# Hand-synchronised three-layer GNN message passing plus windowed segment-softmax attention over destination-sorted edges, with both residual layernorms

A Trainium2 kernel in raw Bass, reviewed for correctness before it was run.

## The reference

~~~python
import numpy as np
import jax
import jax.numpy as jnp
def _softmax(x, axis=-1):
    return jax.nn.softmax(x, axis=axis)
def _gelu(x):
    return jax.nn.gelu(x, approximate=True)
def _silu(x):
    return jax.nn.silu(x)
def _sigmoid(x):
    return jax.nn.sigmoid(x)
def _layernorm(x, axis=-1, eps=1e-05):
    m = jnp.mean(x, axis=axis, keepdims=True)
    v = jnp.var(x, axis=axis, keepdims=True)
    return (x - m) / jnp.sqrt(v + eps)
def _scatter_add(tgt, idx, src, axis=0):
    return tgt.at[idx].add(src)
def _segment_sum(src, seg, n):
    return jax.ops.segment_sum(src, seg, n)
kernel_name = 'mk_gnn_resnorm_d2_gnn_r8_f2a292'
def setup_inputs(seed: int=0):
    np.random.seed(seed)
    _w = jnp.asarray
    def _rec_inputs():
        import jax
        import jax.numpy as jnp
        _gk = jax.random.key(seed)
        x = -0.000202 + 1 * jax.random.normal(jax.random.fold_in(_gk, 1), (6250, 128), jnp.float32)
        src = jax.random.randint(jax.random.fold_in(_gk, 2), (200000,), 0, 6250, jnp.int32)
        dst = jax.random.randint(jax.random.fold_in(_gk, 3), (200000,), 0, 6250, jnp.int32)
        _o = jnp.argsort(dst, stable=True)
        src = src[_o]
        dst = dst[_o]
        edge_attr_16 = 0.000254156 + 0.999948 * jax.random.normal(jax.random.fold_in(_gk, 12), (200000, 16), jnp.float32)
        return (x, src, dst, edge_attr_16)
    x, src, dst, edge_attr_16 = _rec_inputs()
    def _L0_gnn_setup():
        import jax, jax.numpy as jnp
        import numpy as np
        N_NODES = 6250
        N_EDGES = 100000
        HIDDEN = 128
        EDGE_FEAT = 16
        N_LAYERS = 3
        key = jax.random.key(seed)
        ks = jax.random.split(key, 8)
        s1 = 1.0 / np.sqrt(HIDDEN + EDGE_FEAT)
        s2 = 1.0 / np.sqrt(HIDDEN)
        return {'x': jax.random.normal(ks[0], (N_NODES, HIDDEN), jnp.float32), 'edge_index': jax.random.randint(ks[1], (2, N_EDGES), 0, N_NODES, jnp.int32), 'edge_attr': jax.random.normal(ks[2], (N_EDGES, EDGE_FEAT), jnp.float32), 'W1': jax.random.normal(ks[3], (N_LAYERS, HIDDEN + EDGE_FEAT, HIDDEN), jnp.float32) * s1, 'b1': jnp.zeros((N_LAYERS, HIDDEN), jnp.float32), 'W2': jax.random.normal(ks[4], (N_LAYERS, HIDDEN, HIDDEN), jnp.float32) * s2, 'b2': jnp.zeros((N_LAYERS, HIDDEN), jnp.float32), 'Wself': jax.random.normal(ks[5], (N_LAYERS, HIDDEN, HIDDEN), jnp.float32) * s2, 'bself': jnp.zeros((N_LAYERS, HIDDEN), jnp.float32)}
    _L0_gnn_all = _L0_gnn_setup()
    _L0_gnn_in = {k: v for k, v in _L0_gnn_all.items() if k in ('W1', 'b1', 'W2', 'b2', 'Wself', 'bself')}
    del _L0_gnn_all
    def _L1_gnn_setup():
        import jax, jax.numpy as jnp
        import numpy as np
        N_NODES = 6250
        N_EDGES = 100000
        DIM = 128
        key = jax.random.key(seed)
        ks = jax.random.split(key, 8)
        scale = 1.0 / np.sqrt(DIM)
        z = jax.random.normal(ks[0], (N_NODES, DIM), dtype=jnp.float32)
        Wq = jax.random.normal(ks[1], (DIM, DIM), dtype=jnp.float32) * scale
        Wk = jax.random.normal(ks[2], (DIM, DIM), dtype=jnp.float32) * scale
        Wv = jax.random.normal(ks[3], (DIM, DIM), dtype=jnp.float32) * scale
        bq = jnp.zeros((DIM,), dtype=jnp.float32)
        bk = jnp.zeros((DIM,), dtype=jnp.float32)
        bv = jnp.zeros((DIM,), dtype=jnp.float32)
        src = jax.random.randint(ks[4], (N_EDGES,), 0, N_NODES, dtype=jnp.int32)
        dst = jax.random.randint(ks[5], (N_EDGES,), 0, N_NODES, dtype=jnp.int32)
        return {'z': z, 'Wq': Wq, 'bq': bq, 'Wk': Wk, 'bk': bk, 'Wv': Wv, 'bv': bv, 'src': src, 'dst': dst}
    _L1_gnn_all = _L1_gnn_setup()
    _L1_gnn_in = {k: v for k, v in _L1_gnn_all.items() if k in ('Wq', 'bq', 'Wk', 'bk', 'Wv', 'bv')}
    del _L1_gnn_all
    return {'x': x, 'src': src, 'dst': dst, 'edge_attr_16': edge_attr_16, 'L0_gnn_W1': _L0_gnn_in['W1'], 'L0_gnn_b1': _L0_gnn_in['b1'], 'L0_gnn_W2': _L0_gnn_in['W2'], 'L0_gnn_b2': _L0_gnn_in['b2'], 'L0_gnn_Wself': _L0_gnn_in['Wself'], 'L0_gnn_bself': _L0_gnn_in['bself'], 'L1_gnn_Wq': _L1_gnn_in['Wq'], 'L1_gnn_bq': _L1_gnn_in['bq'], 'L1_gnn_Wk': _L1_gnn_in['Wk'], 'L1_gnn_bk': _L1_gnn_in['bk'], 'L1_gnn_Wv': _L1_gnn_in['Wv'], 'L1_gnn_bv': _L1_gnn_in['bv']}
def reference(x, src, dst, edge_attr_16, L0_gnn_W1, L0_gnn_b1, L0_gnn_W2, L0_gnn_b2, L0_gnn_Wself, L0_gnn_bself, L1_gnn_Wq, L1_gnn_bq, L1_gnn_Wk, L1_gnn_bk, L1_gnn_Wv, L1_gnn_bv):
    import jax
    import jax.numpy as jnp
    def _L0_gnn_ref(x, edge_index, edge_attr, W1, b1, W2, b2, Wself, bself):
        import jax, jax.numpy as jnp
        import numpy as np
        N_NODES = 6250
        N_EDGES = 100000
        HIDDEN = 128
        EDGE_FEAT = 16
        N_LAYERS = 3
        src = edge_index[0]
        dst = edge_index[1]
        n = x.shape[0]
        ones = jnp.ones((src.shape[0], 1), x.dtype)
        cnt = jax.ops.segment_sum(ones, dst, num_segments=n)
        denom = jnp.maximum(cnt, 1.0)
        for l in range(W1.shape[0]):
            msg_in = jnp.concatenate([x[src], edge_attr], axis=1)
            h = jax.nn.relu(msg_in @ W1[l] + b1[l]) @ W2[l] + b2[l]
            aggr = jax.ops.segment_sum(h, dst, num_segments=n) / denom
            x = x @ Wself[l] + bself[l] + aggr
        return x
    def _L1_gnn_ref(z, Wq, bq, Wk, bk, Wv, bv, src, dst):
        import jax, jax.numpy as jnp
        import numpy as np
        N_NODES = 6250
        N_EDGES = 100000
        DIM = 128
        tau = 1.0 / np.sqrt(z.shape[-1] * 1.0)
        n = z.shape[0]
        q = z @ Wq + bq
        k = z @ Wk + bk
        v = z @ Wv + bv
        e = jnp.einsum('ed,ed->e', k[src], q[dst]) * jnp.asarray(tau, z.dtype)
        m = jax.ops.segment_max(e, dst, num_segments=n)
        m = jnp.where(jnp.isfinite(m), m, jnp.zeros_like(m))
        ex = jnp.exp(e - m[dst])
        denom = jax.ops.segment_sum(ex, dst, num_segments=n)
        num = jax.ops.segment_sum(ex[:, None] * v[src], dst, num_segments=n)
        h = num / jnp.where(denom > 0, denom, jnp.ones_like(denom))[:, None]
        return h
    edge_index = jnp.stack([src, dst])
    x = _layernorm(x + _L0_gnn_ref(x, edge_index, edge_attr_16, L0_gnn_W1, L0_gnn_b1, L0_gnn_W2, L0_gnn_b2, L0_gnn_Wself, L0_gnn_bself), axis=-1)
    x = _layernorm(x + _L1_gnn_ref(x, L1_gnn_Wq, L1_gnn_bq, L1_gnn_Wk, L1_gnn_bk, L1_gnn_Wv, L1_gnn_bv, src, dst), axis=-1)
    return x
_drawn_inputs = setup_inputs
def setup_inputs(seed=0):
    import zlib
    import numpy as np
    out = dict(_drawn_inputs(seed))
    spreads = {'L0_gnn_b1': (0.0, 0.1),
     'L0_gnn_b2': (0.0, 0.1),
     'L0_gnn_bself': (0.0, 0.1),
     'L1_gnn_bq': (0.0, 0.563),
     'L1_gnn_bk': (0.0, 0.8),
     'L1_gnn_bv': (0.0, 0.1)}
    factors = {}
    for name, (base, spread) in spreads.items():
        noise = np.random.default_rng([zlib.crc32(name.encode()), seed]).standard_normal(out[name].shape)
        drawn = base * np.exp(spread * noise) if base else spread * noise
        out[name] = jnp.asarray(drawn.astype(out[name].dtype))
    for name, factor in factors.items():
        out[name] = (out[name] * factor).astype(out[name].dtype)
    return out
~~~

## The kernel

A first version; none has passed the check yet.

The kernel runs the whole two-block graph network on one core, with explicit semaphores and engine-level loops. Sorted edges are cut into 392 groups of 512. Each group's destinations fall in a 32-node window starting at the group minimum, so segment sums become one-hot matmuls into that window. Edge inputs are gathered by indirect DMA through four slots, and W2 is applied after averaging. Attention keeps a running maximum, denominator and numerator per node and rescales the window for each group.

~~~python
from contextlib import ExitStack
import concourse.bass as bass
from concourse import mybir
P = 128
N_NODES, N_EDGES, D, DE, N_LAYERS = 6250, 200000, 128, 16, 3
TILES = 4
GROUP = P * TILES
SLOTS = 4
ROWS = 98
ROUNDS = 4
GROUPS = ROWS * ROUNDS
WIN = 32
CHUNK = 512
CHUNKS = 13
NODES = CHUNK * CHUNKS
NTILES = -(-N_NODES // P)
LAST_ROWS = N_NODES - (NTILES - 1) * P
PAD_DST = N_NODES
EPS = 1e-5
TAU = float(D) ** -0.5
MASKED = -1e30
NO_MAX = -1e20
fp32 = mybir.dt.float32
i32 = mybir.dt.int32
ALU = mybir.AluOpType
ACT = mybir.ActivationFunctionType
AX = mybir.AxisListType
def gnn_attention(nc, x, src, dst, edge_attr, W1, b1, W2, b2, Wself, bself, Wq, bq, Wk, bk, Wv, bv, out):
    ctx = ExitStack()
    with ctx:
        def sb(name, shape, dt=fp32):
            return ctx.enter_context(nc.sbuf_tensor(name, shape, dt))
        def ps(name, shape, dt=fp32):
            return ctx.enter_context(nc.psum_tensor(name, shape, dt))
        def sem(name):
            return ctx.enter_context(nc.semaphore(name))
        gather_rows = nc.dram_tensor("gather_rows", (NODES, D), fp32, kind="Internal").ap()
        kv_rows = nc.dram_tensor("kv_rows", (NODES, 2 * D), fp32, kind="Internal").ap()
        z_rows = nc.dram_tensor("z_rows", (NODES, D), fp32, kind="Internal").ap()
        base_dram = nc.dram_tensor("base_dram", (ROUNDS, ROWS), i32, kind="Internal").ap()
        nodeT = sb("nodeT", [P, NODES])
        acc = sb("acc", [P, 2, NODES])
        maxB = sb("maxB", [P, NODES])
        iotaN = sb("iotaN", [P, NODES])
        dstT = sb("dstT", [P, GROUPS, TILES])
        srcT = sb("srcT", [P, GROUPS, TILES], i32)
        base_row = sb("base_row", [1, GROUPS], i32)
        ident = sb("ident", [P, P])
        ones = sb("ones", [P, P])
        w1x = sb("w1x", [P, D])
        w1e = sb("w1e", [TILES * DE, TILES, D])
        w2 = sb("w2", [P, D])
        wself = sb("wself", [P, D])
        b1_row = sb("b1_row", [1, D])
        b2_row = sb("b2_row", [1, D])
        bself_col = sb("bself_col", [P, 1])
        wq = sb("wq", [P, D])
        wkv = sb("wkv", [P, 2 * D])
        bkv_row = sb("bkv_row", [1, 2 * D])
        bq_col = sb("bq_col", [P, 1])
        idx = [sb(f"idx{s}", [P, TILES], i32) for s in range(SLOTS)]
        attr = sb("attr", [P, SLOTS, TILES * DE])
        attrT = sb("attrT", [TILES * DE, SLOTS, P])
        onehot = sb("onehot", [P, 2, TILES, WIN])
        work = sb("work", [P, SLOTS * TILES * 2 * D])
        msg = work[:, 0:SLOTS * TILES * D].rearrange("p (s j f) -> p s j f", s=SLOTS, j=TILES)
        kv = work[:, :].rearrange("p (s j f) -> p s j f", s=SLOTS, j=TILES)
        natural = work[0:ROWS, 0:ROUNDS * GROUP].rearrange("p (r e) -> p r e", r=ROUNDS)
        natural_i = work[0:ROWS, ROUNDS * GROUP:2 * ROUNDS * GROUP].bitcast(i32).rearrange("p (r e) -> p r e", r=ROUNDS)
        keysT = sb("keysT", [P, 2, TILES * P])
        score = sb("score", [P, 2, TILES, WIN])
        diag = sb("diag", [P, P])
        gmax = sb("gmax", [P, 1])
        group_max = sb("group_max", [P, WIN])
        new_max = sb("new_max", [P, WIN])
        decay = sb("decay", [P, WIN])
        rows_in = sb("rows_in", [P, 2, D])
        stage = sb("stage", [P, CHUNK])
        stage2 = sb("stage2", [P, CHUNK])
        ind = sb("ind", [P, CHUNK])
        x_stage = sb("x_stage", [P, CHUNK])
        outside = sb("outside", [P, TILES, WIN])
        group_den = sb("group_den", [P, WIN])
        tau_bq = sb("tau_bq", [P, 1])
        rows_out = sb("rows_out", [P, TILES, D])
        z_out = sb("z_out", [P, D])
        zT = sb("zT", [P, P])
        stats = sb("stats", [P, 6])
        mv = sb("mv", [P, 2])
        std = sb("std", [P, 1])
        rstd = sb("rstd", [P, 1])
        base_i = sb("base_i", [ROWS, ROUNDS], i32)
        eps_col = sb("eps_col", [P, 1])
        zero_col = sb("zero_col", [P, 1])
        psA = ps("psA", [P, 512])
        psB = ps("psB", [P, 512])
        psC = ps("psC", [P, 512])
        psD = ps("psD", [P, 512])
        psE = ps("psE", [P, 512])
        psF = ps("psF", [P, 512])
        psG = ps("psG", [P, 512])
        psH = ps("psH", [P, 512])
        s_w = sem("s_w")
        s_layer_w = sem("s_layer_w")
        s_const = sem("s_const")
        s_attr = [sem(f"s_attr{s}") for s in range(SLOTS)]
        s_gather = [sem(f"s_gather{s}") for s in range(SLOTS)]
        s_idx = sem("s_idx")
        s_pool = sem("s_pool")
        s_slot_free = sem("s_slot_free")
        s_attrT = sem("s_attrT")
        s_attrT_sb = sem("s_attrT_sb")
        s_edge_term = sem("s_edge_term")
        s_pre = sem("s_pre")
        s_relu = sem("s_relu")
        s_onehot = sem("s_onehot")
        s_scatter = sem("s_scatter")
        s_node = {}
        def seq(name):
            if name not in s_node:
                s_node[name] = sem("prep_" + name)
            return s_node[name]
        s_diag = sem("s_diag")
        s_h = sem("s_h")
        s_hT = sem("s_hT")
        s_keysT = sem("s_keysT")
        s_keysT_ps = sem("s_keysT_ps")
        s_kv_ps = sem("s_kv_ps")
        s_kv_sb = sem("s_kv_sb")
        s_kv_st = sem("s_kv_st")
        s_masked = sem("s_masked")
        s_maxB_ps = sem("s_maxB_ps")
        s_mean = sem("s_mean")
        s_mix = sem("s_mix")
        s_nw = sem("s_nw")
        s_o = sem("s_o")
        s_out = sem("s_out")
        s_probs = sem("s_probs")
        s_q_ps = sem("s_q_ps")
        s_rows_ps = sem("s_rows_ps")
        s_rows_sb = sem("s_rows_sb")
        s_rows_st = sem("s_rows_st")
        s_scoreT = sem("s_scoreT")
        s_score_ps = sem("s_score_ps")
        s_shifted = sem("s_shifted")
        s_std = sem("s_std")
        s_var = sem("s_var")
        s_x3 = sem("s_x3")
        s_x_in = sem("s_x_in")
        s_x_ps = sem("s_x_ps")
        s_x_sb = sem("s_x_sb")
        s_xs = sem("s_xs")
        s_z = sem("s_z")
        s_zT = sem("s_zT")
        s_zT_ps = sem("s_zT_ps")
        s_z_in = sem("s_z_in")
        s_z_st = sem("s_z_st")
        s_tau_bq = sem("s_tau_bq")
        s_tick = sem("s_tick")
        def hold(engine, semaphore, value):
            engine.wait_ge(semaphore, value)
            engine.sem_inc(s_tick, 1)
        class Chain:
            def __init__(self, engine, semaphore, before):
                self.engine, self.semaphore, self.count = engine, semaphore, before
            def link(self, instruction, held=False):
                instruction.then_inc(self.semaphore, 1)
                self.count = self.count + 1
                self.engine.wait_ge(self.semaphore, self.count)
                if held:
                    self.engine.sem_inc(s_tick, 1)
        s_node_chain, s_z_chain, s_attn_chain, s_out_chain = sem("s_node_chain"), sem("s_z_chain"), sem("s_attn_chain"), sem("s_out_chain")
        s_load, s_ld2 = sem("s_load"), sem("s_ld2")
        s_nat, s_tp, s_tc = sem("s_nat"), sem("s_tp"), sem("s_tc")
        s_v = sem("s_v")
        psX = [psA, psB]
        FULL = N_EDGES // GROUP - 3 * ROWS
        REST = N_EDGES % GROUP
        with nc.Block() as block:
            @block.sync
            def _(sp):
                for n, table in enumerate((dst, src)):
                    if n:
                        sp.wait_ge(s_nat, 5)
                    else:
                        sp.wait_ge(s_nat, 1)
                    for r in range(ROUNDS - 1):
                        sp.dma_start(natural_i[:, r, :], table[r * ROWS * GROUP:(r + 1) * ROWS * GROUP]
                                     .rearrange("(p e) -> p e", e=GROUP)).then_inc(s_load, 16)
                    o = (ROUNDS - 1) * ROWS * GROUP
                    sp.dma_start(natural_i[0:FULL, 3, :], table[o:o + FULL * GROUP].rearrange("(p e) -> p e", e=GROUP)).then_inc(s_load, 16)
                    sp.dma_start(natural_i[FULL:FULL + 1, 3, 0:REST], table[o + FULL * GROUP:N_EDGES].rearrange("(p e) -> p e", p=1)).then_inc(s_load, 16)
                sp.wait_ge(s_nat, 3)
                with nc.allow_non_contiguous_dma(reason="392 numbers, once"):
                    sp.dma_start(base_dram.rearrange("r p -> p r"), base_i[:, :]).then_inc(s_ld2, 16)
                sp.wait_ge(s_ld2, 16)
                sp.dma_start(base_row[:, :], base_dram.rearrange("(a r) p -> a (r p)", a=1)).then_inc(s_ld2, 16)
                sp.wait_ge(s_ld2, 32)
            @block.scalar
            def _(act):
                act.dma_start(wq[:, :], Wq).then_inc(s_w, 16)
                act.dma_start(wkv[:, 0:D], Wk).then_inc(s_w, 16)
                act.dma_start(wkv[:, D:2 * D], Wv).then_inc(s_w, 16)
                act.dma_start(bkv_row[:, 0:D], bk.rearrange("(a f) -> a f", a=1)).then_inc(s_w, 16)
                act.dma_start(bkv_row[:, D:2 * D], bv.rearrange("(a f) -> a f", a=1)).then_inc(s_w, 16)
                act.dma_start(bq_col[:, :], bq.rearrange("(p a) -> p a", a=1)).then_inc(s_w, 16)
                act.wait_ge(s_w, 96)
            @block.gpsimd
            def _(pool):
                pool.memset(ident[:, :], 0.0).then_inc(s_const, 1)
                pool.memset(ones[:, :], 1.0)
                pool.wait_ge(s_const, 1)
                pool.affine_select(out=ident[:, :], in_=ident[:, :], compare_op=ALU.not_equal, fill=1.0, base=0,
                                   pattern=[[-1, P]], channel_multiplier=1).then_inc(s_const, 1)
                pool.iota(iotaN[:, :], pattern=[[1, NODES]], base=0, channel_multiplier=0,
                          allow_small_or_imprecise_dtypes=True).then_inc(s_const, 1)
                pool.memset(w1e[:, :, :], 0.0)
                pool.memset(attr[:, :, :], 0.0).then_inc(s_const, 1)
            @block.vector
            def _(dve):
                dve.sem_inc(s_slot_free, SLOTS)
                nc.vector.memset(eps_col[:, :], EPS)
                nc.vector.memset(zero_col[:, :], 0.0)
                nc.vector.memset(nodeT[:, :], 0.0)
                nc.vector.memset(acc[:, :, :], 0.0)
                nc.vector.memset(natural_i[:, 3, :], PAD_DST).then_inc(s_nat, 1)
                dve.wait_ge(s_load, 80)
                nc.vector.tensor_copy(natural[:, :, :], natural_i[:, :, :]).then_inc(s_nat, 1)
                dve.wait_ge(s_nat, 2)
                nc.vector.tensor_reduce(base_i[:, :], natural[:, :, :], AX.X, ALU.min).then_inc(s_nat, 1)
                for n in range(2):
                    for t in range(16):
                        r, j = t // 4, t % 4
                        dve.wait_ge(s_tp, 16 * n + t + 1)
                        table = srcT if n else dstT
                        nc.vector.tensor_copy(table[:, r * ROWS:(r + 1) * ROWS, j], psX[t % 2][:, 0:ROWS]).then_inc(s_tc, 1)
                    if n == 0:
                        nc.vector.memset(natural_i[:, 3, :], 0).then_inc(s_nat, 1)
                        dve.wait_ge(s_nat, 4)
                        dve.wait_ge(s_tp, 16)
                        dve.sem_inc(s_nat, 1)
                        dve.wait_ge(s_load, 160)
                        nc.vector.tensor_copy(natural[:, :, :], natural_i[:, :, :]).then_inc(s_nat, 1)
            @block.tensor
            def _(pe):
                pe.wait_ge(s_const, 2)
                for n in range(2):
                    pe.wait_ge(s_nat, 6 if n else 2)
                    for t in range(16):
                        r, j = t // 4, t % 4
                        if 16 * n + t >= 2:
                            pe.wait_ge(s_tc, 16 * n + t - 1)
                        nc.tensor.transpose(psX[t % 2][:, 0:ROWS], natural[:, r, j:GROUP:TILES], ident[0:ROWS, 0:ROWS]).then_inc(s_tp, 1)
        s_wl = sem("s_wl")
        with nc.Block() as block:
            @block.sync
            def _(sp):
                sp.dma_start(w1x[:, :], W1[0, 0:D, :]).then_inc(s_wl, 16)
                sp.dma_start(b1_row[:, :], b1[0:1, :]).then_inc(s_wl, 16)
                s = seq("x_in")
                def load(t, rows):
                    sp.wait_ge(seq("xT_ps"), t)
                    sp.dma_start(rows_in[0:rows, 0, :], x[bass.ds(t * P, rows), :]).then_inc(s, 16)
                sp.dma_start(rows_in[:, 0, :], x[0:P, :]).then_inc(s, 16)
                with sp.Fori(1, NTILES - 1) as t:
                    load(t, P)
                load(NTILES - 1, LAST_ROWS)
            @block.tensor
            def _(pe):
                pe.wait_ge(s_wl, 32)
                def tile(t, rows):
                    pe.wait_ge(seq("x_in"), (t + 1) * 16)
                    nc.tensor.transpose(psA[:, 0:rows], rows_in[0:rows, 0, :], ident[0:rows, 0:rows]).then_inc(seq("xT_ps"), 1)
                    pe.wait_ge(s_v, t + 1)
                    nc.tensor.matmul(psB[0:rows, 0:D], stage[:, 0:rows], w1x[:, :], start=True, stop=False)
                    nc.tensor.matmul(psB[0:rows, 0:D], ones[0:1, 0:rows], b1_row[:, :], start=False, stop=True).then_inc(seq("row0_ps"), 1)
                with pe.Fori(0, NTILES - 1) as t:
                    tile(t, P)
                tile(NTILES - 1, LAST_ROWS)
            @block.vector
            def _(dve):
                def tile(t, rows):
                    dve.wait_ge(seq("xT_ps"), t + 1)
                    nc.vector.tensor_copy(stage[:, 0:rows], psA[:, 0:rows])
                    nc.vector.tensor_copy(nodeT[:, bass.ds(t * P, rows)], psA[:, 0:rows]).then_inc(s_v, 1)
                    dve.wait_ge(seq("row0_ps"), t + 1)
                    nc.vector.tensor_copy(rows_out[0:rows, 0, :], psB[0:rows, 0:D]).then_inc(seq("row0_sb"), 1)
                    dve.wait_ge(seq("row0_st"), (t + 1) * 16)
                with dve.Fori(0, NTILES - 1) as t:
                    tile(t, P)
                tile(NTILES - 1, LAST_ROWS)
            @block.scalar
            def _(act):
                def tile(t, rows):
                    act.wait_ge(seq("row0_sb"), t + 1)
                    act.dma_start(gather_rows[bass.ds(t * P, rows), :], rows_out[0:rows, 0, :]).then_inc(seq("row0_st"), 16)
                with act.Fori(0, NTILES - 1) as t:
                    tile(t, P)
                tile(NTILES - 1, LAST_ROWS)
                act.wait_ge(seq("row0_st"), NTILES * 16)
        ITERS = GROUPS // SLOTS
        with nc.Fori(0, N_LAYERS) as layer:
            with nc.Block() as block:
                @block.sync
                def _(sp):
                    for j in range(TILES):
                        sp.dma_start(w1e[DE * j:DE * (j + 1), j, :], W1[bass.ds(layer, 1), D:D + DE, :].rearrange("a k f -> (a k) f")).then_inc(s_layer_w, 16)
                    def load(g, u, start, edges=GROUP):
                        sp.wait_ge(s_slot_free, layer * GROUPS + g + 1)
                        sp.dma_start(attr[0:edges // TILES, u, :],
                                     edge_attr[bass.ds(start, edges), :].rearrange("(p j) k -> p (j k)", j=TILES)).then_inc(s_attr[u], 16)
                    with sp.Fori(0, ITERS - 1) as it:
                        for u in range(SLOTS):
                            load(it * SLOTS + u, u, (it * SLOTS + u) * GROUP)
                    g = GROUPS - SLOTS
                    load(g, 0, g * GROUP)
                    load(g + 1, 1, (g + 1) * GROUP)
                    load(g + 2, 2, (g + 2) * GROUP, REST)
                    load(g + 3, 3, N_EDGES - GROUP)
                    hold(sp, s_layer_w, (layer + 1) * 64)
                @block.gpsimd
                def _(pool):
                    with pool.Fori(0, ITERS) as it:
                        for u in range(SLOTS):
                            n = layer * GROUPS + it * SLOTS + u + 1
                            hold(pool, s_idx, n)
                            for j in range(TILES):
                                nc.gpsimd.indirect_dma_start(msg[:, u, j, :], None, gather_rows[0:N_NODES, :],
                                                             bass.IndirectOffsetOnAxis(ap=idx[u][:, j:j + 1], axis=0)).then_inc(s_gather[u], 16)
                @block.scalar
                def _(act):
                    def copy_idx(g, u):
                        hold(act, s_slot_free, layer * GROUPS + g + 1)
                        nc.scalar.activation(idx[u][:, :], srcT[:, bass.ds(g, 1), :].rearrange("p a j -> p (a j)"), ACT.Copy).then_inc(s_idx, 1)
                    def attr_copy(g, u):
                        act.wait_ge(s_attrT, layer * GROUPS + g + 1)
                        nc.scalar.activation(attrT[:, u, :], (psC, psD)[u % 2][0:TILES * DE, 0:P], ACT.Copy).then_inc(s_attrT_sb, 1)
                    def relu(g, u):
                        act.wait_ge(s_pre, layer * GROUPS + g + 1)
                        nc.scalar.activation(msg[:, u, :, :], msg[:, u, :, :], ACT.Relu).then_inc(s_relu, 1)
                    for u in range(SLOTS - 1):
                        copy_idx(u, u)
                    attr_copy(0, 0)
                    attr_copy(1, 1)
                    with act.Fori(0, ITERS - 1) as it:
                        for u in range(SLOTS):
                            g = it * SLOTS + u
                            attr_copy(g + 2, (u + 2) % SLOTS)
                            relu(g, u)
                            copy_idx(g + SLOTS - 1, (u + SLOTS - 1) % SLOTS)
                    for u in range(SLOTS):
                        g = GROUPS - SLOTS + u
                        if u + 2 < SLOTS:
                            attr_copy(g + 2, u + 2)
                        relu(g, u)
                        if u == 0:
                            copy_idx(g + SLOTS - 1, SLOTS - 1)
                @block.tensor
                def _(pe):
                    def attr_transpose(g, u, it):
                        hold(pe, s_attr[u], (layer * ITERS + it + 1) * 16)
                        nc.tensor.transpose((psC, psD)[u % 2][0:TILES * DE, 0:P], attr[:, u, :], ident[:, :]).then_inc(s_attrT, 1)
                    def edge_term(g, u):
                        pe.wait_ge(s_attrT_sb, layer * GROUPS + g + 1)
                        nc.tensor.matmul((psA, psB)[u % 2][:, :], attrT[:, u, :], w1e[:, :, :].rearrange("p j f -> p (j f)"),
                                         start=True, stop=True).then_inc(s_edge_term, 1)
                    def scatter(g, u):
                        n = layer * GROUPS + g + 1
                        pe.wait_ge(s_onehot, n)
                        for j in range(TILES):
                            nc.tensor.matmul((psE, psF)[u % 2][:, WIN:2 * WIN], ones[:, :], onehot[:, u % 2, j, :], start=(j == 0), stop=(j == TILES - 1))
                        pe.wait_ge(s_relu, n)
                        for j in range(TILES):
                            last = nc.tensor.matmul((psE, psF)[u % 2][:, 0:WIN], msg[:, u, j, :], onehot[:, u % 2, j, :], start=(j == 0), stop=(j == TILES - 1))
                        last.then_inc(s_scatter, 1)
                    pe.wait_ge(s_layer_w, (layer + 1) * 64)
                    attr_transpose(0, 0, 0)
                    attr_transpose(1, 1, 0)
                    edge_term(0, 0)
                    with pe.Fori(0, ITERS - 1) as it:
                        for u in range(SLOTS):
                            g = it * SLOTS + u
                            edge_term(g + 1, (u + 1) % SLOTS)
                            attr_transpose(g + 2, (u + 2) % SLOTS, it + (u + 2) // SLOTS)
                            scatter(g, u)
                    for u in range(SLOTS):
                        g = GROUPS - SLOTS + u
                        if u + 1 < SLOTS:
                            edge_term(g + 1, u + 1)
                        if u + 2 < SLOTS:
                            attr_transpose(g + 2, u + 2, ITERS - 1)
                        scatter(g, u)
                @block.vector
                def _(dve):
                    regs = [nc.vector.alloc_register(f"base{u}") for u in range(SLOTS)]
                    with dve.Fori(0, ITERS) as it:
                        nc.vector.load(regs, base_row[0:1, bass.ds(it * SLOTS, SLOTS)])
                        bases = [nc.vector.snap(r, min_val=0, max_val=PAD_DST) for r in regs]
                        def make_onehot(u):
                            nc.vector.tensor_tensor(onehot[:, u % 2, :, :],
                                                    iotaN[:, bass.ds(bases[u], WIN)].unsqueeze(1).to_broadcast([P, TILES, WIN]),
                                                    dstT[:, bass.ds(it * SLOTS + u, 1), :].rearrange("p a j -> p j a").to_broadcast([P, TILES, WIN]),
                                                    ALU.is_equal).then_inc(s_onehot, 1)
                        make_onehot(0)
                        for u in range(SLOTS):
                            n = layer * GROUPS + it * SLOTS + u + 1
                            dve.wait_ge(s_gather[u], (layer * ITERS + it + 1) * 64)
                            dve.wait_ge(s_edge_term, n)
                            m = msg[:, u, :, :].rearrange("p j f -> p (j f)")
                            nc.vector.tensor_tensor(m, (psA, psB)[u % 2][:, :], m, ALU.add).then_inc(s_pre, 1)
                            if u + 1 < SLOTS:
                                make_onehot(u + 1)
                            dve.wait_ge(s_scatter, n)
                            a = acc[:, :, bass.ds(bases[u], WIN)]
                            nc.vector.tensor_tensor(a, a, (psE, psF)[u % 2][:, 0:2 * WIN].rearrange("p (c w) -> p c w", c=2),
                                                    ALU.add).then_inc(s_slot_free, 1)
            with nc.Block() as block:
                @block.sync
                def _(sp):
                    sp.dma_start(w2[:, :], W2[bass.ds(layer, 1), :, :].rearrange("a k f -> (a k) f")).then_inc(s_nw, 16)
                    sp.dma_start(wself[:, :], Wself[bass.ds(layer, 1), :, :].rearrange("a k f -> (a k) f")).then_inc(s_nw, 16)
                    sp.dma_start(b2_row[:, :], b2[bass.ds(layer, 1), :]).then_inc(s_nw, 16)
                    sp.dma_start(bself_col[:, :], bself[bass.ds(layer, 1), :].rearrange("a (p b) -> (a p) b", b=1)).then_inc(s_nw, 16)
                    nxt = (layer + 1) % N_LAYERS
                    sp.dma_start(w1x[:, :], W1[bass.ds(nxt, 1), 0:D, :].rearrange("a k f -> (a k) f")).then_inc(s_nw, 16)
                    sp.dma_start(b1_row[:, :], b1[bass.ds(nxt, 1), :]).then_inc(s_nw, 16)
                    hold(sp, s_nw, (layer + 1) * 96)
                    with sp.Fori(0, CHUNKS) as c:
                        sp.wait_ge(s_rows_sb, layer * CHUNKS + c + 1)
                        sp.dma_start(gather_rows[bass.ds(c * CHUNK, CHUNK), :].rearrange("(s p) f -> p s f", p=P), rows_out[:, :, :]).then_inc(s_rows_st, 16)
                    hold(sp, s_rows_st, (layer + 1) * CHUNKS * 16)
                @block.vector
                def _(dve):
                    with dve.Fori(0, CHUNKS) as c:
                        n = layer * CHUNKS + c + 1
                        total, count = acc[:, 0, bass.ds(c * CHUNK, CHUNK)], acc[:, 1, bass.ds(c * CHUNK, CHUNK)]
                        chain = Chain(dve, s_node_chain, (n - 1) * 2)
                        chain.link(nc.vector.tensor_scalar(stage2[:, :], count, 1.0, None, ALU.max))
                        chain.link(nc.vector.reciprocal(stage2[:, :], stage2[:, :]))
                        nc.vector.tensor_tensor(ind[:, :], count, stage2[:, :], ALU.mult)
                        nc.vector.tensor_tensor(stage[:, :], total, stage2[:, :], ALU.mult).then_inc(s_mean, 1)
                        dve.wait_ge(s_rows_ps, n)
                        nc.vector.tensor_copy(rows_out[:, :, :], psB[:, :].rearrange("p (s f) -> p s f", s=TILES)).then_inc(s_rows_sb, 1)
                        nc.vector.tensor_copy(acc[:, :, bass.ds(c * CHUNK, CHUNK)], zero_col[:, :].unsqueeze(1).to_broadcast([P, 2, CHUNK]))
                        hold(dve, s_rows_st, n * 16)
                @block.tensor
                def _(pe):
                    hold(pe, s_nw, (layer + 1) * 96)
                    with pe.Fori(0, CHUNKS) as c:
                        n = layer * CHUNKS + c + 1
                        pe.wait_ge(s_mean, n)
                        nc.tensor.matmul(psA[:, :], w2[:, :], stage[:, :], start=True, stop=False)
                        nc.tensor.matmul(psA[:, :], b2_row[:, :], ind[0:1, :], start=False, stop=False)
                        nc.tensor.matmul(psA[:, :], wself[:, :], nodeT[:, bass.ds(c * CHUNK, CHUNK)], start=False, stop=True).then_inc(s_x_ps, 1)
                        pe.wait_ge(s_x_sb, n)
                        for s in range(TILES):
                            nc.tensor.matmul(psB[:, s * D:(s + 1) * D], x_stage[:, s * P:(s + 1) * P], w1x[:, :], start=True, stop=False)
                            last = nc.tensor.matmul(psB[:, s * D:(s + 1) * D], ones[0:1, :], b1_row[:, :], start=False, stop=True)
                        last.then_inc(s_rows_ps, 1)
                @block.scalar
                def _(act):
                    hold(act, s_nw, (layer + 1) * 96)
                    with act.Fori(0, CHUNKS) as c:
                        hold(act, s_x_ps, layer * CHUNKS + c + 1)
                        nc.scalar.activation(nodeT[:, bass.ds(c * CHUNK, CHUNK)], psA[:, :], ACT.Identity, bias=bself_col[:, :])
                        nc.scalar.activation(x_stage[:, :], psA[:, :], ACT.Identity, bias=bself_col[:, :]).then_inc(s_x_sb, 1)
        def layernorm(dve, chain, n, y, result, signal):
            chain.link(nc.vector.bn_stats(stats[:, :], y), held=True)
            nc.vector.bn_aggr(mv[:, :], stats[:, :]).then_inc(s_var, 1)
            dve.wait_ge(s_std, n)
            chain.link(nc.vector.reciprocal(rstd[:, :], std[:, :]))
            nc.vector.tensor_scalar(result, y, mv[:, 0:1], rstd[:, :], ALU.subtract, ALU.mult).then_inc(signal, 1)
        def root(act, n):
            act.wait_ge(s_var, n)
            nc.scalar.activation(std[:, :], mv[:, 1:2], ACT.Sqrt, bias=eps_col[:, :]).then_inc(s_std, 1)
        with nc.Block() as block:
            @block.sync
            def _(sp):
                def tile(t, rows):
                    sp.dma_start(rows_in[0:rows, 0, :], x[bass.ds(t * P, rows), :]).then_inc(s_x_in, 16)
                    sp.wait_ge(s_z, t + 1)
                    sp.dma_start(z_rows[bass.ds(t * P, P), :], z_out[:, :]).then_inc(s_z_st, 16)
                    sp.wait_ge(s_kv_sb, t + 1)
                    sp.dma_start(kv_rows[bass.ds(t * P, P), :], rows_out[:, 0:2, :].rearrange("p a f -> p (a f)")).then_inc(s_kv_st, 16)
                with sp.Fori(0, NTILES - 1) as t:
                    tile(t, P)
                tile(NTILES - 1, LAST_ROWS)
                sp.wait_ge(s_z_st, NTILES * 16)
                sp.wait_ge(s_kv_st, NTILES * 16)
            @block.scalar
            def _(act):
                nc.scalar.mul(tau_bq[:, :], bq_col[:, :], TAU).then_inc(s_tau_bq, 1)
                act.wait_ge(s_tau_bq, 1)
                with act.Fori(0, NTILES) as t:
                    nc.scalar.activation(x_stage[:, 0:P], nodeT[:, bass.ds(t * P, P)], ACT.Copy).then_inc(s_xs, 1)
                    root(act, t + 1)
                    act.wait_ge(s_zT_ps, t + 1)
                    nc.scalar.activation(zT[:, :], psC[:, 0:P], ACT.Copy).then_inc(s_zT, 1)
                    hold(act, s_q_ps, t + 1)
                    nc.scalar.activation(nodeT[:, bass.ds(t * P, P)], psD[:, 0:P], ACT.Identity, bias=tau_bq[:, :], scale=TAU)
            @block.tensor
            def _(pe):
                with pe.Fori(0, NTILES) as t:
                    pe.wait_ge(s_xs, t + 1)
                    nc.tensor.transpose(psA[:, 0:P], x_stage[:, 0:P], ident[:, :]).then_inc(s_x3, 1)
                    pe.wait_ge(s_z, t + 1)
                    nc.tensor.transpose(psC[:, 0:P], z_out[:, :], ident[:, :]).then_inc(s_zT_ps, 1)
                    pe.wait_ge(s_zT, t + 1)
                    nc.tensor.matmul(psD[:, 0:P], wq[:, :], zT[:, :], start=True, stop=True).then_inc(s_q_ps, 1)
                    nc.tensor.matmul(psB[:, 0:2 * D], zT[:, :], wkv[:, :], start=True, stop=False)
                    nc.tensor.matmul(psB[:, 0:2 * D], ones[0:1, :], bkv_row[:, :], start=False, stop=True).then_inc(s_kv_ps, 1)
            @block.vector
            def _(dve):
                nc.vector.memset(maxB[:, :], NO_MAX)
                with dve.Fori(0, NTILES) as t:
                    dve.wait_ge(s_x_in, (t + 1) * 16)
                    dve.wait_ge(s_x3, t + 1)
                    chain = Chain(dve, s_z_chain, t * 3)
                    chain.link(nc.vector.tensor_tensor(rows_out[:, 3, :], psA[:, 0:P], rows_in[:, 0, :], ALU.add))
                    layernorm(dve, chain, t + 1, rows_out[:, 3, :], z_out[:, :], s_z)
                    dve.wait_ge(s_kv_ps, t + 1)
                    nc.vector.tensor_copy(rows_out[:, 0:2, :].rearrange("p a f -> p (a f)"), psB[:, 0:2 * D]).then_inc(s_kv_sb, 1)
                    dve.wait_ge(s_kv_st, (t + 1) * 16)
                    hold(dve, s_z_st, (t + 1) * 16)
        with nc.Block() as block:
            @block.gpsimd
            def _(pool):
                with pool.Fori(0, ITERS) as it:
                    for u in range(SLOTS):
                        hold(pool, s_idx, N_LAYERS * GROUPS + it * SLOTS + u + 1)
                        for j in range(TILES):
                            nc.gpsimd.indirect_dma_start(kv[:, u, j, :], None, kv_rows[0:N_NODES, :],
                                                         bass.IndirectOffsetOnAxis(ap=idx[u][:, j:j + 1], axis=0)).then_inc(s_gather[u], 16)
            @block.scalar
            def _(act):
                def copy_idx(g, u):
                    hold(act, s_slot_free, N_LAYERS * GROUPS + g + 1)
                    nc.scalar.activation(idx[u][:, :], srcT[:, bass.ds(g, 1), :].rearrange("p a j -> p (a j)"), ACT.Copy).then_inc(s_idx, 1)
                def group(g, u):
                    act.wait_ge(s_keysT_ps, g + 1)
                    nc.scalar.activation(keysT[:, 0, :], psA[:, :], ACT.Copy).then_inc(s_keysT, 1)
                    act.wait_ge(s_shifted, g + 1)
                    nc.scalar.activation(decay[:, :], decay[:, :], ACT.Exp)
                    nc.scalar.activation(score[:, 0, :, :], score[:, 0, :, :], ACT.Exp).then_inc(s_probs, 1)
                for u in range(SLOTS):
                    copy_idx(u, u)
                with act.Fori(0, ITERS - 1) as it:
                    for u in range(SLOTS):
                        group(it * SLOTS + u, u)
                        copy_idx(it * SLOTS + u + SLOTS, u)
                for u in range(SLOTS):
                    group(GROUPS - SLOTS + u, u)
            @block.tensor
            def _(pe):
                regs = [nc.tensor.alloc_register(f"pbase{u}") for u in range(SLOTS)]
                with pe.Fori(0, ITERS) as it:
                    nc.tensor.load(regs, base_row[0:1, bass.ds(it * SLOTS, SLOTS)])
                    bases = [nc.tensor.snap(r, min_val=0, max_val=PAD_DST) for r in regs]
                    for u in range(SLOTS):
                        n = it * SLOTS + u + 1
                        hold(pe, s_gather[u], (N_LAYERS * ITERS + it + 1) * 64)
                        for j in range(TILES):
                            last = nc.tensor.transpose(psA[:, j * P:(j + 1) * P], kv[:, u, j, 0:D], ident[:, :])
                        last.then_inc(s_keysT_ps, 1)
                        hold(pe, s_keysT, n)
                        for j in range(TILES):
                            last = nc.tensor.matmul(psB[:, j * WIN:(j + 1) * WIN], keysT[:, 0, j * P:(j + 1) * P], nodeT[:, bass.ds(bases[u], WIN)], start=True, stop=True)
                        last.then_inc(s_score_ps, 1)
                        hold(pe, s_masked, n)
                        nc.tensor.transpose(psC[:, 0:P], score[:, 0, :, :].rearrange("p j w -> p (j w)"), ident[:, :]).then_inc(s_scoreT, 1)
                        hold(pe, s_diag, n)
                        nc.tensor.matmul(psD[:, 0:P], ones[:, :], diag[:, :], start=True, stop=True).then_inc(s_maxB_ps, 1)
                        hold(pe, s_probs, n)
                        for j in range(TILES):
                            nc.tensor.matmul(psE[:, 0:WIN], kv[:, u, j, D:2 * D], score[:, 0, j, :], start=(j == 0), stop=(j == TILES - 1))
                        nc.tensor.matmul(psF[:, 0:P], ones[:, :], score[:, 0, :, :].rearrange("p j w -> p (j w)"), start=True, stop=True).then_inc(s_mix, 1)
            @block.vector
            def _(dve):
                regs = [nc.vector.alloc_register(f"abase{u}") for u in range(SLOTS)]
                with dve.Fori(0, ITERS) as it:
                    nc.vector.load(regs, base_row[0:1, bass.ds(it * SLOTS, SLOTS)])
                    bases = [nc.vector.snap(r, min_val=0, max_val=PAD_DST) for r in regs]
                    for u in range(SLOTS):
                        n = it * SLOTS + u + 1
                        chain = Chain(dve, s_attn_chain, (n - 1) * 5)
                        chain.link(nc.vector.tensor_tensor(outside[:, :, :],
                                                iotaN[:, bass.ds(bases[u], WIN)].unsqueeze(1).to_broadcast([P, TILES, WIN]),
                                                dstT[:, bass.ds(it * SLOTS + u, 1), :].rearrange("p a j -> p j a").to_broadcast([P, TILES, WIN]),
                                                ALU.not_equal))
                        sc = score[:, 0, :, :].rearrange("p j w -> p (j w)")
                        dve.wait_ge(s_score_ps, n)
                        nc.vector.scalar_tensor_tensor(sc, outside[:, :, :].rearrange("p j w -> p (j w)"), MASKED, psB[:, 0:P], ALU.mult, ALU.add).then_inc(s_masked, 1)
                        dve.wait_ge(s_scoreT, n)
                        chain.link(nc.vector.reduce_max(gmax[:, :], psC[:, 0:P], AX.X))
                        nc.vector.tensor_scalar(diag[:, :], ident[:, :], gmax[:, :], None, ALU.mult).then_inc(s_diag, 1)
                        dve.wait_ge(s_maxB_ps, n)
                        win = maxB[:, bass.ds(bases[u], WIN)]
                        chain.link(nc.vector.reduce_max(group_max[:, :], psD[:, 0:P].rearrange("p (j w) -> p w j", j=TILES), AX.X))
                        chain.link(nc.vector.tensor_tensor(new_max[:, :], group_max[:, :], win, ALU.max))
                        nc.vector.tensor_tensor(decay[:, :], win, new_max[:, :], ALU.subtract)
                        nc.vector.tensor_tensor(score[:, 0, :, :], score[:, 0, :, :], new_max[:, :].unsqueeze(1).to_broadcast([P, TILES, WIN]), ALU.subtract).then_inc(s_shifted, 1)
                        dve.wait_ge(s_mix, n)
                        nc.vector.tensor_copy(win, new_max[:, :])
                        a = acc[:, :, bass.ds(bases[u], WIN)]
                        nc.vector.tensor_tensor(a, a, decay[:, :].unsqueeze(1).to_broadcast([P, 2, WIN]), ALU.mult)
                        chain.link(nc.vector.tensor_reduce(group_den[:, :], psF[:, 0:P].rearrange("p (j w) -> p w j", j=TILES), AX.X, ALU.add))
                        a0, a1 = acc[:, 0, bass.ds(bases[u], WIN)], acc[:, 1, bass.ds(bases[u], WIN)]
                        nc.vector.tensor_tensor(a1, a1, group_den[:, :], ALU.add)
                        nc.vector.tensor_tensor(a0, a0, psE[:, 0:WIN], ALU.add).then_inc(s_slot_free, 1)
        with nc.Block() as block:
            @block.sync
            def _(sp):
                def tile(t, rows):
                    sp.dma_start(rows_in[:, 0, :], z_rows[bass.ds(t * P, P), :]).then_inc(s_z_in, 16)
                    sp.wait_ge(s_o, t + 1)
                    sp.dma_start(out[bass.ds(t * P, rows), :], z_out[0:rows, :]).then_inc(s_out, 16)
                with sp.Fori(0, NTILES - 1) as t:
                    tile(t, P)
                tile(NTILES - 1, LAST_ROWS)
                sp.wait_ge(s_out, NTILES * 16)
            @block.scalar
            def _(act):
                with act.Fori(0, NTILES) as t:
                    root(act, t + 1 + NTILES)
            @block.tensor
            def _(pe):
                with pe.Fori(0, NTILES) as t:
                    pe.wait_ge(s_h, t + 1)
                    nc.tensor.transpose(psA[:, 0:P], stage[:, 0:P], ident[:, :]).then_inc(s_hT, 1)
            @block.vector
            def _(dve):
                with dve.Fori(0, NTILES) as t:
                    den = acc[:, 1, bass.ds(t * P, P)]
                    chain = Chain(dve, s_out_chain, t * 5)
                    chain.link(nc.vector.scalar_tensor_tensor(stage2[:, 0:P], den, 0.0, den, ALU.is_equal, ALU.add))
                    chain.link(nc.vector.reciprocal(stage2[:, 0:P], stage2[:, 0:P]))
                    nc.vector.tensor_tensor(stage[:, 0:P], acc[:, 0, bass.ds(t * P, P)], stage2[:, 0:P], ALU.mult).then_inc(s_h, 1)
                    dve.wait_ge(s_z_in, (t + 1) * 16)
                    dve.wait_ge(s_hT, t + 1)
                    chain.link(nc.vector.tensor_tensor(rows_out[:, 3, :], psA[:, 0:P], rows_in[:, 0, :], ALU.add))
                    layernorm(dve, chain, t + 1 + NTILES, rows_out[:, 3, :], z_out[:, :], s_o)
                    hold(dve, s_out, (t + 1) * 16)
def kernel(**inputs):
    import numpy as _np
    import concourse.bacc as _bacc
    from concourse import mybir as _mybir
    from concourse.bass_utils import run_bass_kernel_spmd as _run
    nc = _bacc.Bacc("TRN2", target_bir_lowering=False, num_devices=1)
    names = ["x", "src", "dst", "edge_attr_16", "L0_gnn_W1", "L0_gnn_b1", "L0_gnn_W2", "L0_gnn_b2", "L0_gnn_Wself", "L0_gnn_bself",
             "L1_gnn_Wq", "L1_gnn_bq", "L1_gnn_Wk", "L1_gnn_bk", "L1_gnn_Wv", "L1_gnn_bv"]
    arrays, args = {}, []
    for name in names:
        a = _np.ascontiguousarray(inputs[name])
        arrays[f"in_{name}"] = a
        args.append(nc.dram_tensor(f"in_{name}", a.shape, _mybir.dt.from_np(a.dtype), kind="ExternalInput").ap())
    out = nc.dram_tensor("out", (N_NODES, D), _mybir.dt.float32, kind="ExternalOutput").ap()
    gnn_attention(nc, *args, out)
    r = _run(nc, [arrays], core_ids=[0])
    return r.results[0]["out"]
~~~

## The check

The check is the build for the chip, then a run in the instruction-level simulator with its race detector on. The run must end, and the outputs must be finite and agree with the reference within bounds. The ways it can end:

A. it passes
B. a data race: two accesses to the same memory (SBUF, PSUM or DRAM) that nothing orders, a PSUM bank conflict among them
C. a semaphore race: a wait that different increments can meet, or an increment or clear that is not ordered with a wait and can change what the wait sees
D. deadlock or hang: instructions wait on each other for ever, whether the build finds the cycle, the simulator stops, or the run times out
E. NaN or inf turns up in an output or on the way
F. wrong values: finite, but they differ from the reference by more than the check allows
G. a read of memory that was never written or still holds another tile's data, or an access out of bounds
H. the build refuses the kernel: no space, an operand or instruction that the hardware rules do not allow, or a check of the builder such as low-precision accumulation
I. the chip stops the program with an error

## The review, before the run

**Same-engine read-after-write on `acc`.** The message loop gets the least trust. Consecutive windows overlap, and `nc.vector.tensor_tensor(a, a, (psE, psF)...` carries no `Chain`. The Trainium skill, "VectorE: DVE Perf Modes", says program order alone does not protect such a read. Here group g+1 waits `s_scatter`. That scatter needs `s_relu`, and the relu needs `s_pre` from a DVE add issued after group g's accumulate. The path is closed. In attention, the five links per group (`(n - 1) * 5`) cover `outside`, `gmax`, `group_max`, `new_max` and `group_den`. The last link also covers the decay multiply before `a1` and `a0`.

**Slots.** `s_slot_free` starts at 4, so waiting for `layer * GROUPS + g + 1` means group g-4 is finished. This guards `attr`, `idx` and `msg`/`kv`. `s_gather[u]` gains 4×16 per trip against `* 64`, and the attention offset `N_LAYERS * ITERS` matches. The peak is 392×64 = 25088.

**PSUM in the message loop.**
- psA/psB: `edge_term(g+2)` follows `scatter(g)`, which waited for the relu and so for DVE's read.
- psC/psD: `attr_transpose(g+2)` follows `edge_term(g)`, which waited for the ACT copy.
- psE/psF: `scatter(g+2)` waits for one-hot g+2, issued on DVE after accumulate g.
- The count and message sums share a bank but run one after the other. The second start clears bits and not data (the Trainium skill, "PSUM — Partial Sum Buffer").

**PSUM in the other blocks.** Attention uses six separate banks, each released by `s_keysT`, `s_masked`, `s_diag`, `s_probs` or the next `s_masked`. In the z block, psD is read by an activation with no increment. The next `s_xs` comes later on ACT, and PE waits for it.

**Liveness.** ACT runs `attr_copy(g+2)`, `relu(g)`, `copy_idx(g+3)`. PE runs `edge_term(g+1)`, `attr_transpose(g+2)`, `scatter(g)`. Each wait points to an earlier step, and the epilogue covers groups 388 to 391 exactly.

**Preparation.** Five DMAs give 80, then 160. `s_nat` runs 1 to 6, and the bare `sem_inc` sits behind `wait_ge(s_nat, 4)` and `wait_ge(s_tp, 16)`. The stride-4 transposes give edge 4p+j, matching the attribute layout.

**Other counts.** `s_nw` gets 6×16 = 96 per layer and `s_layer_w` gets 64. The chains use 2, 3, 5 and 5 links, matching their bases. `s_var`/`s_std` are offset by NTILES in the last block. `s_tick` has many writers and no waiter.

**Bounds and space.** 390 full groups plus 320 edges: FULL = 96, REST = 320. The largest base is 6250, and 6250+32 = 6282 ≤ 6656. A group spans about 16 nodes, so 32 is ample. SBUF comes to about 195,000 bytes per partition against roughly 208 KiB usable. PSUM uses exactly eight banks.

**Uninitialised data.** `attr`, `w1e`, `nodeT` and `acc` are set first. The short attribute load leaves old finite rows. Padding edges have src 0 and dst 6250, which is never output. Columns 6272 to 6281 of `nodeT` hold finite layer output rather than q, and only padding windows read them. The last x tile leaves 22 stale but written rows.

**Numerics.** Masked scores are about -1e30 and the initial maximum is -1e20, so every difference stays finite and exp gives 0 or 1. Applying W2 after the mean, with `ind` multiplying `b2_row`, matches the reference. tau scales both q and its bias, and zero denominators become one. All feature, weight and score data is fp32.

**Remaining doubt.** The builder must accept the integer output of the minimum `tensor_reduce`, the register expression `(layer + 1) % N_LAYERS` with a provable range, and merging a size-one layer dimension in W1's `rearrange`. Block exits must also drain the engines, because several memsets carry no semaphore.

Chances: A 0.58, B 0.09, C 0.05, D 0.04, E 0.02, F 0.06, G 0.03, H 0.12, I 0.01.

Forecast: A.

## The result

The version passed the check.

## Why

The version passed. No earlier try and no run with a part left out is shown, so the ordering below is read from the code and each slip is not run.

**`acc` in the message loop.** Neighbouring windows can overlap, so group g+1 may read columns group g wrote, with no `Chain` between them. The order comes through other engines. DVE issues the accumulate of g, then the pre-activation add of g+1, which raises `s_pre`. ACT's relu waits for that, `scatter` waits for `s_relu`, and DVE waits for `s_scatter` before it reads `acc` again. Dropping `pe.wait_ge(s_relu, n)` would open this path for slots 1 to 3, whose one-hot is issued before the previous accumulate (slot 0's is issued after it), and would also let PE read unfinished messages.

**Slots.** `dve.sem_inc(s_slot_free, SLOTS)` seeds 4. A wait for `layer * GROUPS + g + 1` therefore needs groups up to g-4 finished, which is when that slot's `attr`, `idx` and `msg` are dead. Without the seed the first `copy_idx` would wait for 1, and the only other increment needs that group's gather: a hang.

**ACT's order in the message loop.** `relu(g, u)` stands before `copy_idx(g + SLOTS - 1, ...)`, which waits for g+4, that is, groups up to g-1. Had a copy for g+4 stood before `relu(g)`, ACT would wait for group g's accumulate while that accumulate waited for the relu behind it in ACT's own queue.

**PSUM pairs.** `edge_term(g+2)` writes the bank of g only after `scatter(g)`, which waited for the relu and so for DVE's read. `scatter(g+2)` waits for one-hot g+2, issued on DVE after the accumulate of g. The counts and messages of a group share a bank, but all the count matmuls come before the message matmuls in PE's program order. Interleaving the two groups would let the second start clear the first's written-bits.

**Attention.** Five links per group match `(n - 1) * 5`. The link on `group_den` also stands between the decay multiply on `a` and the adds into `a1` and `a0`. `maxB` is overwritten after `dve.wait_ge(s_mix, n)`, and the next group's links stand before its next read.

**Padding.** 200000 edges are 390 full groups and 320 more. `memset(natural_i[:, 3, :], PAD_DST)` sends padding to node 6250, which is never output. The second memset, to 0, keeps padding sources in range. Without it the earlier 6250 would remain, one past the last row of `gather_rows[0:N_NODES, :]`.

**Numerics.** Masked scores sit near -1e30 and the starting maximum at -1e20. An untouched column keeps -1e20, so its scores go to exp of about -1e30, which is 0, and its decay is exp(0) = 1. With both constants equal, masked lanes of an untouched column would have added 1 each to the denominator.

**Not settled.** The pass shows that the builder accepted the integer output of `tensor_reduce`, `(layer + 1) % N_LAYERS` and the W1 `rearrange`, and that no race was found on the memsets without an increment. It does not show by what rule, nor what `s_tick` in `hold` is for. That the 32-node window is wide enough is shown only for the destinations that were run, and its margin is not shown.

## On a chip

The pass leaves open real timing: the skill's VectorE page reports stale same-engine reads on silicon where no semaphore stands between, and the code covers the dependent pairs traced above by links or round trips through other engines, which a chip run would test. No chip run is shown.

## The review in hindsight

The forecast was right. The deciding step was following `acc` from one group to the next through `s_pre`, `s_relu` and `s_scatter`, where no link is visible, and then closing slots and banks with the same counting.

One reason is too narrow. The review says of `nodeT` columns 6272 to 6281 that "only padding windows read them". Group 390 holds 320 real edges, and if its base exceeds 6240 its window reaches past 6271 as well. What keeps this harmless is the mask: no real edge has a destination there, so `MASKED` removes those finite scores. The conclusion stands.

The builder doubts carrying 0.12 for H could not be closed from the code alone. The pass closes them.

## What to carry to other kernels

When an accumulator is read and rewritten on one engine with no semaphore between, look for a round trip through other engines that starts after the write and ends before the next read, because program order on VectorE does not protect it. For a seeded slot counter, work out which group each wait proves finished, then check in each engine's own order that nothing it still has to issue is needed for that. Trace padding elements to their index, window and output row, and check the partly filled last group apart from the wholly padded one.
